# A change to a kernel

A Trainium2 kernel in raw Bass. Each change is traced through the code before it is run; then its result is given, and at the end why.

## The inputs

From the reference program:

~~~python
kernel_name = 'mk_seq_preln_d2_jaxref_r4_b30a8e'
~~~

The reference program's inputs, by name, type and shape:

~~~text
L0_attn_X: float32 [8, 512, 256]
L0_attn_W_Q: float32 [256, 256]
L0_attn_W_K: float32 [256, 256]
L0_attn_W_V: float32 [256, 256]
L0_ffn_Wr: float32 [8, 256]
L0_ffn_br: float32 [8]
L0_ffn_W1: float32 [8, 1024, 256]
L0_ffn_b1: float32 [8, 1024]
L0_ffn_W2: float32 [8, 256, 1024]
L0_ffn_b2: float32 [8, 256]
L1_attn_Wqkv: float32 [768, 256]
L1_attn_Wo: float32 [256, 256]
L1_ffn_wqkv: float32 [2, 256, 1536]
L1_ffn_q_scale: float32 [2, 64]
L1_ffn_k_scale: float32 [2, 64]
L1_ffn_wo: float32 [2, 512, 256]
L1_ffn_ln_g: float32 [2, 256]
L1_ffn_ln_b: float32 [2, 256]
L1_ffn_w1: float32 [2, 256, 1364]
L1_ffn_b1: float32 [2, 1364]
L1_ffn_w2: float32 [2, 682, 256]
L1_ffn_b2: float32 [2, 256]
~~~

## The kernel

This version passes the check below. Parts that the changes do not touch are left out, as marked.

~~~python
from contextlib import ExitStack
import numpy as np
import concourse.bass as bass
from concourse import mybir
F32 = mybir.dt.float32
F32R = mybir.dt.float32r
BF16 = mybir.dt.bfloat16
I32 = mybir.dt.int32
U32 = mybir.dt.uint32
ALU = mybir.AluOpType
ACT = mybir.ActivationFunctionType
AX = mybir.AxisListType.X
P = 128
B, L, D = 8, 512, 256
NT = L // P
DC = D // P
NS = 2
# ... lines 18 to 20 left out
EXPERTS, FF = 8, 1024
# ... lines 22 to 40 left out
        last = chain.mark(dve.bn_stats(stats[:, t, 6 * i:6 * i + 6], src))
# ... lines 42 to 44 left out
        last = tile_stats(dve, chain, parts, stats, t)
# ... lines 46 to 48 left out
        last = chain.mark(dve.bn_aggr(mv[:, t, :], stats[:, t, 0:6 * n]))
# ... lines 50 to 56 left out
def phase_attn0(nc, g):
    with ExitStack() as ctx:
# ... lines 59 to 66 left out
        def sem2(name):
            return [sem(f"{name}{s}") for s in range(NS)]
# ... lines 69 to 78 left out
        qT, kT = stream("qT", [P, DC, L]), stream("kT", [P, DC, L])
# ... lines 80 to 82 left out
        probsT = stream("probsT", [P, NT, P])
# ... lines 84 to 90 left out
        x_in = sem2("x_in")
        dve_chain, var_ready, rstd_ready = sem("dve_chain"), sem2("var_ready"), sem2("rstd_ready")
        xn_ready, xnT_psum, xnT_ready = sem2("xn_ready"), sem2("xnT_psum"), sem2("xnT_ready")
        qk_psum, qk_mults, qk_ready = sem2("qk_psum"), sem2("qk_mults"), sem2("qk_ready")
        v_psum, v_ready = sem2("v_psum"), sem2("v_ready")
        scores_ready, nmax_ready, probs_ready = sem2("scores_ready"), sem2("nmax_ready"), sem2("probs_ready")
        probsT_psum, probsT_ready = sem2("probsT_psum"), sem2("probsT_ready")
        o_psum, x1_ready = sem2("o_psum"), sem2("x1_ready")
        logits_psum, logits_read, kept = sem2("logits_psum"), sem2("logits_read"), sem2("kept")
# ... lines 100 to 120 left out
        with nc.Fori(0, PAIRS) as pair:
            with nc.Block() as block:
# ... lines 123 to 138 left out
                def _(dve):
# ... lines 140 to 159 left out
                    def decayed(s, qt):
# ... lines 161 to 163 left out
                        dve.tensor_tensor(probsT[s][:].rearrange("p a b -> p (a b)"), bank[s][2][:],
# ... lines 165 to 202 left out
                def _(pool):
# ... lines 204 to 208 left out
                    for s in range(NS):
                        for i, dst in enumerate([qT, kT]):
# ... lines 211 to 217 left out
                def _(act):
# ... lines 219 to 229 left out
                    for qt in range(NT):
                        for s in range(NS):
# ... lines 232 to 234 left out
                            act.activation(probs[s][:], bank[s][qt % 2][:], ACT.Exp, bias=nmax[s][:, qt:qt + 1],
                                           accum_out=rsum[s][:, qt:qt + 1]).then_inc(probs_ready[s], 1)
# ... lines 237 to 239 left out
                def _(pe):
# ... lines 241 to 264 left out
                    def scores(s, qt):
# ... lines 266 to 268 left out
                        if qt >= 2:
                            pe.wait_ge(probs_ready[s], qt - 1)
                        for c in range(DC):
                            last = pe.matmul(bank[s][qt % 2][:], qT[s][:, c, qt * P:(qt + 1) * P], kT[s][:, c, :],
                                             start=c == 0, stop=c == DC - 1)
                        last.then_inc(scores_ready[s], 1)
                    def flip(s, qt):
                        pe.wait_ge(probs_ready[s], qt + 1)
                        if qt:
                            pe.wait_ge(probsT_ready[s], qt)
                        for kt in range(NT):
                            last = pe.transpose(bank[s][2][:, (NT - 1 - kt) * P:(NT - kt) * P],
                                                probs[s][:, kt * P:(kt + 1) * P], g.ident[:])
                        last.then_inc(probsT_psum[s], 1)
                    def output(s, qt):
# ... lines 284 to 286 left out
                        for kt in range(NT):
                            last = pe.matmul(bank[s][3][:, 0:D], probsT[s][:, NT - 1 - kt, :], v[s][:, kt, :],
                                             start=kt == 0, stop=kt == NT - 1)
# ... lines 290 to 340 left out
def phase_route(nc, g):
    TE = TILES * EXPERTS
    with ExitStack() as ctx:
# ... lines 344 to 352 left out
        slots_of, ends, base = sb("slots_of", [P, EXPERTS]), sb("ends", [P, EXPERTS]), sb("base", [P, EXPERTS])
# ... lines 354 to 360 left out
        with nc.Block() as block:
# ... lines 362 to 377 left out
            def _(dve):
# ... lines 379 to 400 left out
                step(dve.tensor_tensor(base[:], ends[:], slots_of[:], ALU.subtract))
                step(dve.tensor_scalar(base[:], base[:], float(P), None, ALU.mult))
# ... lines 403 to 409 left out
                step(dve.tensor_tensor(rows[:], rows[:], base[:].unsqueeze(1).to_broadcast([P, TILES, EXPERTS]), ALU.add))
# ... lines 411 to 422 left out
def phase_experts(nc, g):
    with ExitStack() as ctx:
# ... lines 425 to 455 left out
        with nc.Fori(0, SLOT_LOOPS) as loop:
            with nc.Block() as block:
# ... lines 458 to 476 left out
                def _(dve):
# ... lines 478 to 490 left out
                    def rest_w2(j):
                        dve.wait_ge(w2_split, j + 1)
                        low_w2(dve, j, owner[j % 3], slice(FC // 2, FC)).then_inc(w2_rest, 1)
                    def low_units(j):
                        for h in range(2):
                            f = slice(4 * h, 4 * h + 4)
# ... lines 497 to 523 left out
                def _(pool):
                    for j in range(N):
                        e = pool.value_load(g.owner[0:1, bass.ds(loop * N + j, 1)], min_val=0, max_val=EXPERTS - 1)
                        pool.wait_ge(w2_split, j + 1)
                        low_w2(pool, j, e, slice(0, FC // 2)).then_inc(w2_staged, 1)
                @block.scalar
                def _(act):
# ... lines 531 to 536 left out
                    def split(j):
                        if j:
                            act.wait_ge(y_psum, j)
                        for h in range(2):
                            f = slice(4 * h, 4 * h + 4)
# ... lines 542 to 599 left out
            nc.all_engine_barrier(sems_to_clear=sem_range)
H1, DH1 = 16, 16
HG = 4
GROUPS = H1 // HG
HP = H1 // 2
def phase_attn1(nc, g):
    with ExitStack() as ctx:
        def sb(name, shape, dt=F32):
            return ctx.enter_context(nc.sbuf_tensor(f"c_{name}", shape, dt))
        def stream(name, shape, dt=F32):
            return [sb(f"{name}{s}", shape, dt) for s in range(NS)]
        sems = []
        def sem(name):
            sems.append(ctx.enter_context(nc.semaphore(f"c_{name}", num=LOOP_SEMS + len(sems))))
            return sems[-1]
        def sem2(name):
            return [sem(f"{name}{s}") for s in range(NS)]
        QK = 2 * D
        KEYS = NT * (NT + 1) // 2 * P
        w = sb("wqkv1", [P, DC, 3 * D])
        wo = sb("wo1", [P, DC, D])
        rope = sb("rope1", [P, NT, 2, 2, DH1])
        x = stream("cx", [P, NT, D])
        came, yrow = stream("came", [P, NT, D]), stream("yrow", [P, NT, D])
        rowb = stream("rowb", [P, NT], I32)
        probsT = stream("cprobsT", [P, 2, 2, KEYS])
        early = [a[:].rearrange("p c i k -> p (c i k)") for a in probsT]
        xn = [a[:, 0:NT * D].rearrange("p (t n) -> p t n", n=D) for a in early]
        xnT = [a[:, NT * D:NT * D + DC * L].rearrange("p (c l) -> p c l", l=L) for a in early]
        cosed = [a[:, NT * D + DC * L:NT * D + DC * L + QK] for a in early]
        sined = [a[:, NT * D + DC * L + QK:NT * D + DC * L + 2 * QK] for a in early]
        qhl = stream("qhl", [P, H1, 4, DH1], F32R)
        khl = stream("khl", [P, H1, 4, DH1], F32R)
        qT, kT = stream("cqT", [P, HP, L], F32R), stream("ckT", [P, HP, L], F32R)
        v = stream("cv", [P, NT, H1, 2 * DH1])
        raw = stream("raw", [P, NT, GROUPS, P])
        y0 = [a[:, 0:DC].rearrange("p a b n -> p (a b n)").rearrange("p (t n) -> p t n", n=D) for a in raw]
        o, oT = stream("o", [P, NT, D]), xnT
        stats, mv = stream("cstats", [P, NT, 6]), stream("cmv", [P, NT, 2])
        ve, rstd = stream("cve", [P, NT]), stream("crstd", [P, NT])
        rinv = stream("crinv", [P, NT, H1])
        nmax, nmax_hl, nmaxT = sb("cnmax", [P, 2, NT, NS, 2]), sb("nmax_hl", [P, 2, NT, 32], F32R), sb("nmaxT", [32, 2, L], F32R)
        identr = sb("identr", [P, P], F32R)
        bank = [[ctx.enter_context(nc.psum_tensor(f"cbank{s}{i}", [P, L], F32)) for i in range(4)]
                for s in range(NS)]
        score_bank, turned_bank, sum_bank = bank[0][0:3], bank[1][0:3], [bank[s][3] for s in range(NS)]
        c_in, c_set = g.once("c_in"), g.once("c_set")
        y_in = [g.once(f"rows_in{s}") for s in range(NS)]
        x_stored, y_stored = ([g.once(f"{n}_stored{s}") for s in range(NS)] for n in ("x3", "y0"))
        first_in, row_first = g.once("x1_first_in"), g.once("row_first")
        x_in, row_copied = sem2("cx_in"), sem2("row_copied")
        x2_ready, dve_chain, var_ready, rstd_ready = sem2("x2_ready"), sem("c_chain"), sem2("cvar"), sem2("crstd")
        xn_ready, xnT_psum, xnT_ready = sem2("cxn_ready"), sem2("cxnT_psum"), sem2("cxnT_ready")
        qk_psum, v_psum, v_ready = sem2("cqk_psum"), sem2("cv_psum"), sem2("cv_ready")
        turned, rotated, high_ready = sem2("turned"), sem2("rotated"), sem2("high_ready")
        q_split, k_split = sem2("q_split"), sem2("k_split")
        qkT_psum, qkT_ready = sem2("qkT_psum"), sem2("qkT_ready")
# ... lines 657 to 663 stand in the diff
        assert len(sem_range) == len(sems)
        turns = [(s, t) for t in range(NT) for s in range(NS)]
        LAG = 3
        def head(s, c, i):
            return 4 * (c // 2) + (c % 2 ^ s) + 2 * i
        CHUNKS = H1 // 2
        PER_CHUNK = 6
        units = [(c, qt, i, n) for c in range(CHUNKS) for qt, i, n in ((3, 0, 1), (3, 1, 1), (2, 0, 1), (2, 1, 1), (1, 0, 2), (0, 0, 2))]
        pieces = [(c, i, kts) for c in range(CHUNKS) for kts in ((0,), (1,), (3, 2)) for i in range(2)]
        UNITS = len(units)
        assert UNITS == len(pieces) == CHUNKS * PER_CHUNK
        key_start = [sum(NT - j for j in range(kt)) * P for kt in range(NT)]
        MAX_LAG, SCORE_LAG = 3, 11
        rotation = []
        for u in range(UNITS + MAX_LAG):
            if u < UNITS:
                rotation += [("scores", u, s) for s in range(NS)]
            if u >= PER_CHUNK - 1 + MAX_LAG and (u - MAX_LAG) % PER_CHUNK == PER_CHUNK - 1:
                rotation.append(("maxima", (u - MAX_LAG) // PER_CHUNK, 0))
        def score_place(what, u, s=0):
            return score_bank[rotation.index((what, u, s)) % 3]
        def turned_place(j, s):
            return turned_bank[(NS * j + s) % 3]
        def gather(pool, s):
            for t in range(NT):
                pool.indirect_dma_start(yrow[s][:, t, :], None, g.ys_d,
                                        bass.IndirectOffsetOnAxis(ap=rowb[s][:, t:t + 1], axis=0)).then_inc(y_in[s], 16)
        with nc.Block() as block:
            @block.sync
            def _(sp):
                for s in range(NS):
                    sp.dma_start(came[s][:], g.x1_d[s].rearrange("(t p) n -> p t n", p=P)).then_inc(first_in, 16)
                sp.wait_ge(c_set, 1 + NS)
                for s in range(NS):
                    for i, done in enumerate((x_stored[s], y_stored[s])):
                        sp.dma_start(g.x1_d[B + s, i * 2 * P:(i + 1) * 2 * P].rearrange("(p a) n -> p (a n)", p=P),
                                     v[s][:, 0].rearrange("p h d -> p (h d)")).then_inc(done, 16)
                sp.dma_start(w[:], g.Wqkv1T.rearrange("(c p) n -> p c n", p=P)).then_inc(c_in, 16)
                sp.dma_start(rope[:], g.rope1).then_inc(c_in, 16)
                sp.dma_start(wo[:], g.Wo1T.rearrange("(c p) n -> p c n", p=P)).then_inc(c_in, 16)
                for s in range(NS):
                    sp.wait_ge(x_stored[s], 16)
                    sp.wait_ge(y_stored[s], 16)
                sp.wait_ge(first_in, 16 * NS)
                sp.wait_ge(c_in, 48)
            @block.gpsimd
            def _(pool):
                for s in range(NS):
                    pool.tensor_copy(rowb[s][:], g.row_of[:, s * NT:(s + 1) * NT]).then_inc(row_first, 1)
                pool.wait_ge(row_first, NS)
                for s in range(NS):
                    gather(pool, s)
            @block.vector
            def _(dve):
                dve.tensor_copy(identr[:], g.ident[:]).then_inc(c_set, 1)
                for s in range(NS):
                    dve.memset(v[s][:], 0.0).then_inc(c_set, 1)
# ... lines 721 to 725 left out
                    dve.memset(qhl[s][:, :, 2, :].bitcast(F32), 0.0).then_inc(c_set, 1)
                    dve.memset(khl[s][:, :, 2, 2:DH1].bitcast(F32), 0.0).then_inc(c_set, 1)
                    dve.memset(khl[s][:, :, 2, 0:2].bitcast(F32), 1.0).then_inc(c_set, 1)
                dve.memset(nmax_hl[:].bitcast(F32), 0.0).then_inc(c_set, 1)
                dve.wait_ge(c_set, 2 + 5 * NS)
        with nc.Fori(0, PAIRS) as pair:
            with nc.Block() as block:
                @block.sync
                def _(sp):
                    for s in range(NS):
                        sp.wait_ge(x2_ready[s], 1)
                        sp.dma_start(came[s][:], g.x1_d[pair * NS + (NS + s)].rearrange("(t p) n -> p t n", p=P)).then_inc(x_in[s], 16)
                    for c in range(CHUNKS):
                        sp.wait_ge(nmaxT_ready, c + 1)
                        for s in range(NS):
                            for i in range(2):
                                h, row = head(s, c, i), 2 * (2 * s + i)
                                r = 64 * (h % 2) + 2 * DH1
                                sp.dma_start(qT[s][r:r + 2, h // 2, :].bitcast(F32), nmaxT[row:row + 2, c % 2, :].bitcast(F32)).then_inc(nmax_rows[c % 2][s], 16)
                    for s in range(NS):
                        sp.wait_ge(x3_ready[s], NT)
                        sp.dma_start(g.x3_d[pair * NS + s].rearrange("(t p) n -> p t n", p=P), x[s][:]).then_inc(x_stored[s], 16)
                    for s in range(NS):
                        sp.wait_ge(xn_ready[s], 2 * NT)
                        sp.dma_start(g.y_d[0][pair * NS + s].rearrange("(t p) n -> p t n", p=P), y0[s]).then_inc(y_stored[s], 16)
                    for s in range(NS):
                        sp.wait_ge(x_in[s], 16)
                @block.gpsimd
                def _(pool):
                    def power(s, k):
                        pool.wait_ge(var_ready[s], k)
                        pool.tensor_tensor(rstd[s][:], ve[s][:], g.minus_half[:, 0:NT], ALU.pow).then_inc(rstd_ready[s], 1)
                    for s in range(NS):
                        power(s, 1)
                    def low_q(s, t):
                        pool.wait_ge(high_ready[s], 2 * t + 1)
                        src, high = cosed[s][:, 0:D].rearrange("p (h d) -> p h d", d=DH1), qhl[s][:, :, 0, :]
                        pool.tensor_tensor(qhl[s][:, :, 1, :], src, high.bitcast(F32), ALU.subtract).then_inc(q_split[s], 1)
                    for t in range(NT):
                        for s in range(NS):
                            pool.wait_ge(turned[s], 3 * (t + 1))
                            pool.tensor_tensor(cosed[s][:], cosed[s][:], sined[s][:], ALU.add).then_inc(rotated[s], 1)
                            if t or s:
                                low_q(*((s - 1, t) if s else (NS - 1, t - 1)))
                    low_q(NS - 1, NT - 1)
                    for s in range(NS):
                        pool.wait_ge(x2_ready[s], 1)
                        pool.tensor_copy(rowb[s][:], g.row_of[:, bass.ds(pair * (NS * NT) + (NS + s) * NT, NT)]).then_inc(row_copied[s], 1)
                    for s in range(NS):
                        pool.wait_ge(row_copied[s], 1)
                        gather(pool, s)
                    def split_maxima(c):
                        for s in range(NS):
                            pool.wait_ge(nmax_ready[s], PER_CHUNK * (c + 1))
                        if c >= 2:
                            pool.wait_ge(nmaxT_psum, c - 1)
                        src = nmax[:, c % 2].rearrange("p t s i -> p t (s i)")
                        high, low = (nmax_hl[:, c % 2, :, a:2 * NS * 2:2] for a in range(2))
# ... lines 784 to 791 stand in the diff
                def _(dve):
                    chain = Chain(dve, dve_chain)
                    def measure(s, done=0):
                        row_stats(dve, chain, var_ready[s], lambda t: [x[s][:, t, :]], stats[s], mv[s], ve[s], done)
                    def norm(s, k):
                        out = xn[s] if k == 1 else y0[s]
                        for ins in normalised_rows(dve, rstd_ready[s], k, lambda t: [x[s][:, t, :]], mv[s], rstd[s],
                                                   lambda t: [out[:, t, :]]):
                            ins.then_inc(xn_ready[s], 1)
                    def turn(s, t):
                        if t == 1:
                            dve.wait_ge(y_stored[s], pair * 16 + 16)
                        dve.wait_ge(qk_psum[s], t + 1)
                        if t:
                            dve.wait_ge(k_split[s], t)
                            dve.wait_ge(q_split[s], t)
                        def heads(a):
                            return a.rearrange("p (i h d) -> p i h d", i=2, d=DH1)
                        src, out = heads(bank[s][0][:]), heads(sined[s][:])
                        dve.tensor_tensor(heads(cosed[s][:]), src, rope[:, t, :, 0, :].unsqueeze(2).to_broadcast([P, 2, H1, DH1]),
                                          ALU.mult).then_inc(turned[s], 1)
                        for a in range(2):
                            dve.tensor_tensor(out[:, :, :, a::2], src[:, :, :, 1 - a::2],
                                              rope[:, t, :, 1, a::2].unsqueeze(2).to_broadcast([P, 2, H1, DH1 // 2]),
                                              ALU.mult).then_inc(turned[s], 1)
                    def parts(s, t):
                        dve.wait_ge(rotated[s], t + 1)
                        if t:
                            dve.wait_ge(qkT_psum[s], 4 * t)
                        q = cosed[s][:, 0:D].rearrange("p (h d) -> p h d", d=DH1)
                        k = cosed[s][:, D:QK].rearrange("p (h d) -> p h d", d=DH1)
                        twice = [P, H1, 2, DH1]
                        hi = [(qhl[s][:, :, 0::3, :], q), (khl[s][:, :, 0:2, :], k)]
                        for dst, src in hi:
                            dve.tensor_copy(dst, src.unsqueeze(2).to_broadcast(twice)).then_inc(high_ready[s], 1)
                        dve.wait_ge(high_ready[s], 2 * (t + 1))
                        dve.tensor_tensor(khl[s][:, :, 3, :], k, khl[s][:, :, 0, :].bitcast(F32), ALU.subtract).then_inc(k_split[s], 1)
                    def row_max(s, u):
                        c, qt, i, n = units[u]
                        dve.wait_ge(scores_ready[s], u + 1)
                        if u % PER_CHUNK == 0 and c >= 2:
                            dve.wait_ge(nmax_split, c - 1)
                        S = score_place("scores", u, s)[:].rearrange("p (h k) -> p h k", h=n)[:, :, 0:(qt + 1) * P]
                        dve.tensor_reduce(nmax[:, c % 2, qt, s, i:i + n], S, AX, ALU.max, negate=True).then_inc(nmax_ready[s], 1)
                    def outputs(s, i):
                        qt = i
                        dve.wait_ge(raw_psum[s], i + 1)
                        heads = bank[s][i % 2][:].rearrange("p (h d) -> p h d", d=2 * DH1)
                        chain.step(dve.reciprocal(rinv[s][:, qt, :].unsqueeze(2), heads[:, :, DH1:DH1 + 1]))
                        dve.tensor_tensor(o[s][:, qt, :].rearrange("p (h d) -> p h d", d=DH1),
                                          heads[:, :, 0:DH1],
                                          rinv[s][:, qt, :].unsqueeze(2).to_broadcast([P, H1, DH1]), ALU.mult).then_inc(o_ready[s], 1)
                    for s in range(NS):
                        dve.wait_ge(x_stored[s], pair * 16 + 16)
                        dve.wait_ge(y_in[s], pair * (16 * NT) + 16 * NT)
                        dve.tensor_tensor(x[s][:], came[s][:], yrow[s][:], ALU.add).then_inc(x2_ready[s], 1)
                        dve.wait_ge(x2_ready[s], 1)
# ... lines 849 to 856 left out
                    for u in range(UNITS):
# ... lines 858 to 886 left out
                def _(act):
# ... lines 888 to 891 left out
                    def qkT_out(s, t, i):
                        act.wait_ge(qkT_psum[s], 4 * t + i + 1)
                        dst = (qT, kT)[i // 2][s]
# ... lines 895 to 911 left out
                    def exps(s, j):
                        c, i, kts = pieces[j]
                        act.wait_ge(turned_scores[s], j + 1)
                        if j % PER_CHUNK == 0 and c >= 2:
                            act.wait_ge(pv_done[s], 3 * (c - 1))
                        k0, w = key_start[min(kts)], sum((NT - kt) * P for kt in kts)
                        act.activation(probsT[s][:, c % 2, i, k0:k0 + w], turned_place(j, s)[:, 0:w], ACT.Exp).then_inc(probs_ready[s], 1)
                    def raw_out(s, a):
                        act.wait_ge(pv_done[s], 6 * (a + 1))
                        act.activation(raw[s][:, :, a, :], sum_bank[s][:].rearrange("p (a b) -> p a b", b=P), ACT.Copy).then_inc(raw_ready[s], 1)
                    for u in range(UNITS + SCORE_LAG + 3):
                        if (u - MAX_LAG) % PER_CHUNK == PER_CHUNK - 1 and PER_CHUNK <= u - MAX_LAG + 1 <= UNITS:
                            maxima_out((u - MAX_LAG) // PER_CHUNK)
                        j = u - SCORE_LAG
                        for s in range(NS):
                            if 0 <= j < UNITS:
                                exps(s, j)
                        for s in range(NS):
                            if j >= 2 * PER_CHUNK and (j - 2) % (2 * PER_CHUNK) == 0:
                                raw_out(s, (j - 2) // (2 * PER_CHUNK) - 1)
# ... lines 932 to 936 left out
                def _(pe):
# ... lines 938 to 960 left out
                        for i in (2 * which, 2 * which + 1):
                            if 4 * t + i >= 2:
                                pe.wait_ge(qkT_ready[s], 4 * t + i - 1)
                            out = bank[s][2 + i % 2]
                            for a in range(4):
                                p = 4 * (i % 2) + a
                                src = (qhl, khl)[i // 2][s][:, 2 * p:2 * p + 2].rearrange("p h a d -> p (h a d)")
                                last = pe.transpose(out[:, a * P:(a + 1) * P].bitcast(F32R), src, identr[:])
                            last.then_inc(qkT_psum[s], 1)
                    def free_place(what, u, s=0):
                        n = rotation.index((what, u, s))
                        if n >= 3:
                            was, v, r = rotation[n - 3]
                            if was == "scores":
                                pe.wait_ge(nmax_ready[r], v + 1)
                            else:
                                pe.wait_ge(nmaxT_ready, v + 1)
                    def scores(u):
                        c, qt, i0, n = units[u]
                        for s in range(NS):
                            if u == 0:
                                pe.wait_ge(qkT_ready[s], 4 * NT)
                                pe.wait_ge(v_ready[s], NT)
                            free_place("scores", u, s)
                        wide = max(2, qt + 1) * P
                        for i in range(n):
                            for s in range(NS):
                                h = head(s, c, i0 + i)
                                r, p = slice(64 * (h % 2), 64 * (h % 2) + 64), h // 2
                                pe.matmul(score_place("scores", u, s)[:, i * 2 * P:i * 2 * P + wide], qT[s][r, p, qt * P:(qt + 1) * P],
                                          kT[s][r, p, 0:wide], start=True, stop=False)
                            for half in range(2):
                                for s in range(NS):
                                    h = head(s, c, i0 + i)
                                    r = slice(64 * (h % 2), 64 * (h % 2) + 64)
                                    at = i * 2 * P + qt * P
                                    last = pe.matmul(score_place("scores", u, s)[:, at:at + P], g.mask[r, 3 * half, :], g.mask[r, 3 * half + 2, :],
                                                     start=False, stop=half == 1)
                                    if half == 1 and i == n - 1:
                                        last.then_inc(scores_ready[s], 1)
                    def flip_maxima(c):
                        free_place("maxima", c)
                        pe.wait_ge(nmax_split, c + 1)
                        for t in range(NT):
                            last = pe.transpose(score_place("maxima", c)[0:32, t * P:(t + 1) * P].bitcast(F32R), nmax_hl[:, c % 2, t, :], identr[:])
                        last.then_inc(nmaxT_psum, 1)
                    def scores_turned(j):
                        c, i, kts = pieces[j]
                        for s in range(NS):
                            if j % PER_CHUNK == 0:
                                pe.wait_ge(nmax_rows[c % 2][s], 32 * (c // 2 + 1))
                            m = NS * j + s - 3
                            if m >= 0:
                                pe.wait_ge(probs_ready[m % NS], m // NS + 1)
                        for kt in kts:
                            q0 = min(kt, NT - 2)
                            at = 2 * P if kt == NT - 1 else 0
# ... lines 1018 to 1036 stand in the diff
                            for i in range(2):
                                for s in range(NS):
                                    h = head(s, c, i)
                                    r, n = 32 * (h % HG), (NT - kt) * P
                                    last = pe.matmul(sum_bank[s][r:r + 32, kt * P:L], v[s][:, kt, h, :],
                                                     probsT[s][:, c % 2, i, key_start[kt]:key_start[kt] + n],
                                                     start=kt == 0, stop=kt == NT - 1, tile_position=(0, r))
                                    if i == 1 and kt in (0, 1, 3):
                                        last.then_inc(pv_done[s], 1)
                    for s in range(NS):
                        transposes(s)
                    for i in range(len(turns) + LAG):
                        for j, work in enumerate((project, project_v)):
                            if i >= LAG:
                                flip_qk(*turns[i - LAG], j)
                            if i < len(turns):
                                work(*turns[i])
                    for u in range(UNITS + SCORE_LAG + 3):
                        if u < UNITS:
                            scores(u)
                        if (u - MAX_LAG) % PER_CHUNK == PER_CHUNK - 1 and PER_CHUNK <= u - MAX_LAG + 1 <= UNITS:
                            flip_maxima((u - MAX_LAG) // PER_CHUNK)
                        j = u - SCORE_LAG
                        if 0 <= j < UNITS:
                            scores_turned(j)
                        for part in range(3):
                            if j >= 3 and (j - 3 - 2 * part) % PER_CHUNK == 0 and 0 <= j - 3 - 2 * part < UNITS:
                                output((j - 3 - 2 * part) // PER_CHUNK, part)
                    for s in range(NS):
                        for qt in range(NT):
                            pe.wait_ge(raw_ready[s], GROUPS)
                            if qt >= 2:
                                pe.wait_ge(o_ready[s], qt - 1)
                            for i in range(GROUPS):
                                last = pe.transpose(bank[s][qt % 2][:, i * P:(i + 1) * P], raw[s][:, qt, i, :], g.ident[:])
                            last.then_inc(raw_psum[s], 1)
                    for s in range(NS):
                        pe.wait_ge(o_ready[s], NT)
                        for c in range(DC):
                            for t in range(NT):
                                last = pe.transpose(bank[s][2 + c][:, t * P:(t + 1) * P], o[s][:, t, c * P:(c + 1) * P], g.ident[:])
                            last.then_inc(oT_psum[s], 1)
                        pe.wait_ge(oT_ready[s], DC)
                        for t in range(NT):
                            if t >= 2:
                                pe.wait_ge(x3_ready[s], t - 1)
                            for c in range(DC):
                                last = pe.matmul(bank[s][t % 2][:, 0:D], oT[s][:, c, t * P:(t + 1) * P], wo[:, c, :], start=c == 0, stop=c == DC - 1)
                            last.then_inc(wo_psum[s], 1)
            nc.all_engine_barrier(sems_to_clear=sem_range)
        with nc.Block() as block:
            @block.sync
            def _(sp):
                for s in range(NS):
                    sp.wait_ge(x_stored[s], 16 * (PAIRS + 1))
                    sp.wait_ge(y_stored[s], 16 * (PAIRS + 1))
            @block.gpsimd
            def _(pool):
# ... lines 1095 to 1100 left out
UC = (HID + P - 1) // P
def phase_layer(nc, g, layer):
    final = layer == 1
    with ExitStack() as ctx:
# ... lines 1105 to 1119 left out
        def sem2(name):
            return [sem(f"{name}{s}") for s in range(NS)]
# ... lines 1122 to 1142 left out
        qT = [f[:, 0:HP2, :] for f in flipped]
        probsT = [f[:, HP2:UC, :].rearrange("p a (b n) -> p a b n", n=P) for f in flipped]
        kT = stream("kT", [P, HP2, L])
# ... lines 1146 to 1151 left out
        oT, part = paired_streams("oT", [P, HP2, L], "part", [P, DC, L + 1])
        stats, mv = stream("stats", [P, NT, 12]), stream("mv", [P, NT, 2])
        ve, rstd = stream("ve", [P, NT]), stream("rstd", [P, NT])
        UNITS = HP2 * NT
        nmax, rsum, rinv = stream("nmax", [P, UNITS, 2]), stream("rsum", [P, UNITS, 2]), stream("rinv", [P, UNITS, 2])
# ... lines 1157 to 1161 left out
        y_in, yT_psum, yT_ready, yT_split = sem2("y_in"), sem2("yT_psum"), sem2("yT_ready"), sem2("yT_split")
        affine, hT_high, u_done, u_high = sem2("affine"), sem2("hT_high"), sem2("u_done"), sem2("u_high")
        qkv_psum, squared, v_ready, summed = sem2("qkv_psum"), sem2("squared"), sem2("v_ready"), sem2("summed")
        rooted, inv_ready, turned, added = sem2("rooted"), sem2("inv_ready"), sem2("turned"), sem2("added")
        q_rotated, k_rotated = sem2("q_rotated"), sem2("k_rotated")
        qkT_psum, qkT_ready = sem2("qkT_psum"), sem2("qkT_ready")
        scores_ready, nmax_ready, probs_ready, normed = sem2("scores"), sem2("nmax_r"), sem2("probs_r"), sem2("normed")
        rinv_ready = sem2("rinv_ready")
        pT_psum, pT_ready, pv_done, oT_ready = sem2("pT_psum"), sem2("pT_ready"), sem2("pv_done"), sem2("oT_ready")
        wo_psum, y1_ready, shifted = sem2("wo_psum"), sem2("y1_ready"), sem2("shifted")
        chain_sem, var_ready, rstd_ready, hn_ready = sem("chain"), sem2("var"), sem2("rstd_r"), sem2("hn_ready")
        biased, hT_psum, hT_ready = sem2("biased"), sem2("hT_psum"), sem2("hT_ready")
        ag_psum, gate_ready, u_ready = sem2("ag_psum"), sem2("gate_ready"), sem2("u_ready")
        w2_psum, y2_ready, x_in, xadded = sem2("w2_psum"), sem2("y2_ready"), sem2("x_in"), sem2("xadded")
# ... lines 1176 to 1198 left out
        with nc.Block() as block:
            @block.sync
            def _(sp):
# ... lines 1202 to 1206 left out
                for s in range(NS):
                    sp.dma_start(g.y_d[layer][B + s].rearrange("(p a) n -> p (a n)", p=DH2), kT[s][0:DH2].rearrange("p a b -> p (a b)"))\
# ... lines 1209 to 1217 left out
            def _(dve):
                for s in range(NS):
                    dve.memset(yT[s][:, 1, 0:1].bitcast(F32), 0.0)
                    dve.memset(kT[s][:], 0.0).then_inc(w_set, 1)
# ... lines 1222 to 1237 left out
        def turn_of(pair, first):
            with nc.Block() as block:
# ... lines 1240 to 1260 left out
                def _(pool):
                    def add(s, t, j):
                        cols = slice(j * INNER, (j + 1) * INNER)
# ... lines 1264 to 1290 left out
                    for u in range(UNITS):
# ... lines 1292 to 1309 left out
                def _(dve):
# ... lines 1311 to 1343 left out
                    def invert_sums(s, u):
                        dve.wait_ge(probs_ready[s], 2 * (u + 1))
                        dve.reciprocal(rinv[s][:, u, :], rsum[s][:, u, :]).then_inc(rinv_ready[s], 1)
                    for s in range(NS):
                        dve.memset(part[s][:, 1, 0:1].bitcast(F32), 0.0).then_inc(yT_split[s], 1)
                        for c in range(DC):
                            dve.wait_ge(yT_ready[s], c + 1)
                            dve.tensor_tensor(part[s][:, c, c:L + c], bank[s][c][:, 0:L], yT[s][:, c, c:L + c].bitcast(F32), ALU.subtract)\
# ... lines 1352 to 1363 left out
                    for u in range(UNITS + 1):
# ... lines 1365 to 1367 left out
                        for s in range(NS):
                            if u < UNITS:
# ... lines 1370 to 1389 left out
                    def low_rows(s):
                        for c in range(DC):
                            dve.wait_ge(hT_high[s], c + 1)
                            dve.tensor_tensor(yT[s][:, c, 1:L + 1], hT[s][:, c, 1:L + 1], part[s][:, c, 1:L + 1].bitcast(F32), ALU.subtract)\
# ... lines 1394 to 1432 left out
                def _(act):
# ... lines 1434 to 1437 left out
                    def qT_out(s, t):
                        act.wait_ge(qkT_psum[s], 2 * t + 1)
                        act.activation(qT[s][:, :, t * P:(t + 1) * P], bank[s][3][:].rearrange("p (a b) -> p a b", b=P), ACT.Copy)\
                           .then_inc(qkT_ready[s], 1)
                    def kT_out(s, t):
                        act.wait_ge(qkT_psum[s], 2 * t + 2)
                        src = bank[s][kT_bank(t)][:].rearrange("p (a b) -> p a b", b=P)
                        act.activation(kT[s][:, :, t * P:(t + 1) * P], src, ACT.Copy).then_inc(qkT_ready[s], 1)
# ... lines 1446 to 1472 left out
                    def exps(s, u):
# ... lines 1474 to 1478 left out
                        for h in range(2):
                            act.activation(probs[s][:, u % 3, h, 0:n], bank[s][u % 2][:, 2 * P * h:2 * P * h + n], ACT.Exp,
                                           bias=nmax[s][:, u, h:h + 1], accum_out=rsum[s][:, u, h:h + 1]).then_inc(probs_ready[s], 1)
                    def pT_out(s, u):
                        act.wait_ge(pT_psum[s], u + 1)
                        if u >= 2:
                            act.wait_ge(pv_done[s], u - 1)
                        if units[s][u][1]:
                            act.activation(probsT[s][:, u % 2].rearrange("p a b -> p (a b)"), bank[s][2][:], ACT.Copy).then_inc(pT_ready[s], 1)
                        else:
                            act.activation(probsT[s][:, u % 2, 0:4:2, :], bank[s][2][:].rearrange("p (a b) -> p a b", b=P)[:, 0:4:2, :], ACT.Copy)\
                               .then_inc(pT_ready[s], 1)
                    def oT_out(s, i):
                        cp, w = i // NT, i % NT
                        act.wait_ge(pv_done[s], 2 * (i + 1))
                        act.activation(oT[s][:, 2 * cp:2 * cp + 2, w * P:(w + 1) * P], bank[s][3][:, 0:2 * P].rearrange("p (a b) -> p a b", b=P),
                                       ACT.Copy).then_inc(oT_ready[s], 1)
                    for u in range(UNITS + 3):
                        for s in range(NS):
                            if u < UNITS:
                                exps(s, u)
                        for s in range(NS):
                            if 2 <= u < UNITS + 2:
# ... lines 1502 to 1504 left out
                    def high_rows(s):
                        for c in range(DC):
                            act.wait_ge(affine[s], c + 1)
                            act.activation(part[s][:, c, 1:L + 1], hT[s][:, c, 1:L + 1], ACT.Copy).then_inc(hT_high[s], 1)
# ... lines 1509 to 1528 left out
                def _(pe):
# ... lines 1530 to 1538 left out
                    def project(s, t, i):
# ... lines 1540 to 1545 left out
                        for c in range(DC):
                            last = product(bank[s][i][:], [a[:, c, t * P:(t + 1) * P] for a in (yT[s], part[s])],
# ... lines 1548 to 1558 left out
                    def scores(u, streams=range(NS)):
                        for s in streams:
# ... lines 1561 to 1565 left out
                            if u >= 2:
                                pe.wait_ge(probs_ready[s], 2 * (u - 1))
                        for h in range(2):
                            for s in streams:
                                cp, w, half = units[s][u]
                                k0, n = (w - 1, 2) if w else (0, 1)
                                r, p = slice(DH2 * half, DH2 * (half + 1)), 2 * cp + h
                                pe.matmul(bank[s][u % 2][:, 2 * P * h:2 * P * h + n * P], qT[s][r, p, w * P:(w + 1) * P],
                                          kT[s][r, p, k0 * P:(k0 + n) * P], start=True, stop=False)
                            for part in range(2):
                                for s in streams:
                                    cp, w, half = units[s][u]
                                    n = 2 if w else 1
                                    r = slice(DH2 * half, DH2 * (half + 1))
                                    last = pe.matmul(bank[s][u % 2][:, 2 * P * h:2 * P * h + n * P], g.mask[r, 3 * part, :],
                                                     g.mask[r, 3 * part + 3 - n:3 * part + 3, :].rearrange("p a b -> p (a b)"),
                                                     start=False, stop=part == 1)
                                    if h == 1 and part == 1:
# ... lines 1584 to 1595 left out
                    def output(u):
# ... lines 1597 to 1602 left out
                        for h in range(2):
                            for k in range(n):
                                for s in range(NS):
                                    half = units[s][u][2]
                                    head = (2 * (2 * cp + h) + half) * DH2
                                    last = pe.matmul(bank[s][3][DH2 * half:DH2 * (half + 1), h * P:(h + 1) * P], v[s][:, k0 + k, head:head + DH2],
                                                     probsT[s][:, u % 2, 2 * h + k, :], start=k == 0, stop=k == n - 1, tile_position=(0, DH2 * half))
                                    if h == 1 and k == n - 1:
                                        last.then_inc(pv_done[s], 1)
                    def hidden(s, c):
# ... lines 1613 to 1615 left out
                        for i in range(2):
                            for k in range(DC):
                                last = product(bank[s][2 * (c % 2) + i][0:r, :], [w1[a][:, k, i * HID + c * P:i * HID + c * P + r] for a in (1, 0)],
                                               [a[:, k, 1:L + 1] for a in (part[s], yT[s])], k == 0, k == DC - 1)
# ... lines 1620 to 1629 left out
                    for u in range(UNITS + 3):
                        if 2 <= u < UNITS:
# ... lines 1632 to 1634 left out
                        for s in range(NS):
                            if 2 <= u < UNITS + 2:
                                flip(s, u - 2)
                    def attended(s, t):
                        if t == 0:
                            pe.wait_ge(oT_ready[s], UNITS // 2)
# ... lines 1641 to 1691 left out
def shape_tables():
# ... lines 1693 to 1714 left out
    half = np.arange(0, dh, 2, dtype=f)
    invf = (f(1.0) / f(10000.0) ** (half / f(dh))).astype(f)
    fr = (np.arange(L, dtype=f)[:, None] * invf[None, :]).astype(f)
    fr = np.concatenate([fr, fr], axis=-1)
    base = ((half + f(0.4 * dh)) / f(1.4 * dh)).astype(f)
    power = ((np.arange(L, dtype=f) - f(L // 2)) / f(window // 2)).astype(f)
    sc = (base[None, :] ** power[:, None]).astype(f)
# ... lines 1722 to 1733 left out
    t["mask"] = np.concatenate([masks, np.roll(masks, P // 2, axis=0)], axis=1).astype(f)
    return {k: np.ascontiguousarray(v) for k, v in t.items()}
def build(nc, g):
    with g.ctx:
        g.ident, g.shift = g.keep("ident", [P, P]), g.keep("shift", [P, 2, P])
        g.mask, g.minus_half = g.keep("mask", [P, 6, P], BF16), g.keep("minus_half", [P, 2 * H2])
# ... lines 1740 to 1747 left out
        with nc.sbuf_tensor("mask_f32", [P, 6, P], F32) as mask_f32, nc.Block() as block:
# ... lines 1749 to 1753 left out
            def _(dve):
                dve.wait_ge(tables_in, 48)
                dve.tensor_copy(g.mask[:], mask_f32[:]).then_inc(tables_in, 1)
# ... lines 1757 to 1773 left out
def kernel(**inputs):
# ... lines 1775 to 1783 left out
    laid_out = {
# ... lines 1785 to 1795 left out
        "ident_d": tables["ident"], "shift_d": tables["shift"], "mask_d": tables["mask"],
# ... lines 1797 to 1810 left out
~~~

## The check

Each version is built for the chip and then run in the instruction-level simulator with its race detector on. The run must end, and the outputs must be finite and agree with the reference within bounds. A version can fail by a data race, a semaphore race, a deadlock, NaN or inf, wrong values, a read of memory that it has not written, or a refusal by the build. The simulator fills memory that was never written with NaN and refuses most reads of bytes that still belong to an earlier tile.

## Change 1, to the kernel above

~~~diff
--- before.py
+++ after.py
@@ -657,7 +657,7 @@
         scores_ready, nmax_ready, probs_ready = sem2("cscores"), sem2("cnmax_r"), sem2("cprobs_r")
         nmax_high, nmax_split, nmaxT_psum, nmaxT_ready = sem("nmax_high"), sem("nmax_split"), sem("nmaxT_psum"), sem("nmaxT_ready")
         nmax_rows = [sem2(f"nmax_rows{i}") for i in range(2)]
-        turned_scores, pv_done, o_ready = sem2("turned_scores"), sem2("pv_done"), sem2("o_ready")
+        turned_scores, banned_out, pv_done, o_ready = sem2("turned_scores"), sem2("banned_out"), sem2("pv_done"), sem2("o_ready")
         oT_psum, oT_ready, raw_ready, raw_psum = sem2("oT_psum"), sem2("oT_ready"), sem2("raw_ready"), sem2("raw_psum")
         wo_psum, x3_ready = sem2("wo_psum"), sem2("x3_ready")
         sem_range = range(sems[0].num, sems[-1].num + 1)
@@ -784,8 +784,20 @@
                         pool.tensor_copy(high, src).then_inc(nmax_high, 1)
                         pool.wait_ge(nmax_high, c + 1)
                         pool.tensor_tensor(low, src, high.bitcast(F32), ALU.subtract).then_inc(nmax_split, 1)
-                    for c in range(CHUNKS):
-                        split_maxima(c)
+                    def ban_keys(s, c, part):
+                        pool.wait_ge(probs_ready[s], PER_CHUNK * c + 2 * (part + 1))
+                        for kt in ((0,), (1,), (2, 3))[part]:
+                            diagonal = probsT[s][:, c % 2, :, key_start[kt]:key_start[kt] + P]
+                            pool.affine_select(diagonal, diagonal, [[0, 2], [1, P]], ALU.is_ge, 0.0, base=0, channel_multiplier=-1)\
+                                .then_inc(banned_out[s], 1)
+                    for u in range(UNITS + SCORE_LAG + 1):
+                        c, k = divmod(u - PER_CHUNK, PER_CHUNK)
+                        if k == 0 and c < CHUNKS:
+                            split_maxima(c)
+                        j = u - SCORE_LAG
+                        if j >= 1 and j % 2 and j < UNITS:
+                            for s in range(NS):
+                                ban_keys(s, j // PER_CHUNK, j % PER_CHUNK // 2)
                     for s in range(NS):
                         power(s, 2)
                 @block.vector
@@ -1018,19 +1030,13 @@
                             for s in range(NS):
                                 h = head(s, c, i)
                                 r, p = slice(64 * (h % 2), 64 * (h % 2) + 64), h // 2
-                                pe.matmul(turned_place(j, s)[:, at - (kt - q0) * P:at + (NT - kt) * P], kT[s][r, p, kt * P:(kt + 1) * P],
-                                          qT[s][r, p, q0 * P:L], start=True, stop=False)
-                            for half in range(2):
-                                for s in range(NS):
-                                    h = head(s, c, i)
-                                    r = slice(64 * (h % 2), 64 * (h % 2) + 64)
-                                    last = pe.matmul(turned_place(j, s)[:, at:at + P], g.mask[r, 3 * half, :], g.mask[r, 3 * half + 1, :],
-                                                     start=False, stop=half == 1)
-                                    if half == 1 and kt == kts[-1]:
-                                        last.then_inc(turned_scores[s], 1)
+                                last = pe.matmul(turned_place(j, s)[:, at - (kt - q0) * P:at + (NT - kt) * P], kT[s][r, p, kt * P:(kt + 1) * P],
+                                                 qT[s][r, p, q0 * P:L], start=True, stop=True)
+                                if kt == kts[-1]:
+                                    last.then_inc(turned_scores[s], 1)
                     def output(c, part):
                         for s in range(NS):
-                            pe.wait_ge(probs_ready[s], PER_CHUNK * c + 2 * (part + 1))
+                            pe.wait_ge(banned_out[s], NT * c + (1, 2, 4)[part])
                             if part == 0 and c % 2 == 0 and c:
                                 pe.wait_ge(raw_ready[s], c // 2)
                         for kt in ((0,), (1,), (2, 3))[part]:
~~~

### Trace

**Step 1. The hunks in order.**
- Hunk 1 (semaphores): adds the pair `banned_out`, made by `sem2` between `turned_scores` and `pv_done`. It falls inside `sem_range`.
- Hunk 2 (Pool): replaces `for c in range(CHUNKS): split_maxima(c)` with a loop over `u` that interleaves `split_maxima` and the new `ban_keys`. It touches `probsT`, `nmax`, `nmax_hl`, `nmax_high`, `nmax_split`, `probs_ready` and `banned_out`.
- Hunk 3 (PE, `scores_turned`): drops the two mask matmuls per key tile. The score matmul becomes `start=True, stop=True` and carries `turned_scores`.
- Hunk 4 (PE, `output`): the wait on `probs_ready[s]` becomes a wait on `banned_out[s]` at `NT * c + (1, 2, 4)[part]`.

**Step 2. Semaphores.** `sem` numbers each one `LOOP_SEMS + len(sems)`, and the new pair is created before `sem_range` is formed. The assert `len(sem_range) == len(sems)` therefore holds, and the barrier clears the pair on every trip. The Trainium skill's overview gives 256 semaphores per core. `LOOP_SEMS` is in left-out lines, so the total cannot be formed; growth is two.

**Step 3. Turned scores without the mask.** Does anything in the bank depend on the removed matmuls? `pieces` uses `(0,)`, `(1,)` and `(3, 2)`.
- For `kt=3`: `at=256`, `q0=2`, and columns 128:384 are written.
- For `kt=2`: `at=0`, and columns 0:256 are written.

The second overwrites 128:256 with the right product and leaves the data in 256:384. The PSUM page of the Trainium skill says `first_mm` clears bits and not data, so 256:384 survives. ACT reads `w=384` columns, all of them written. The increment sits on the matmul with `kt == kts[-1]`, and matmuls complete in program order, so both products are covered. The two streams use different places, `(NS * j + s) % 3`. Bank reuse is still held by `pe.wait_ge(probs_ready[m % NS], m // NS + 1)`.

**Step 4. Exp of banned scores.** Can it become inf? The maxima come from the masked scores, so a banned entry can exceed its row maximum. Heads have 16 dimensions and the rows are normalised, so a gap near 88 looks unlikely. Printed lines do not bound it further.

**Step 5. `ban_keys` arithmetic.** The starts are `key_start = [0, 512, 896, 1152]`, and `KEYS = 1280`. `diagonal` is `[128, 2, 128]`; its last slice ends at 1280, which is in bounds. The pattern gives `q - p`, kept where it is at least 0. The partition is the key and the free index is the query, so that is causal. Both operands are fp32 in SBUF, so Pool touches no PSUM.

**Step 6. `ban_keys` counts.** First trip: `j=1` at `u=12` gives `c=0`, `part=0`, and waits for `probs_ready` 2, meaning pieces 0 and 1 are done. `j=3` waits for 4. `j=5` waits for 6 and issues two selects. `banned_out` then reads 1, 2, 4. A middle trip, `j=25`: `c=4`, `part=0`, waits for 26, and raises it to 17 = 4·4+1. Last: `j=47` at `u=58`, inside `range(60)`, raises it to 32 = 4·7+4. `output` asks for exactly these values. ACT's reuse of a half waits for `pv_done[s]` at `3 * (c - 1)`, which follows the bans on that half. These counts close.

**Step 7. `split_maxima` trips.** `c, k = divmod(u - PER_CHUNK, PER_CHUNK)` with `PER_CHUNK = 6`.
- `u=6`: (0, 0), calls `split_maxima(0)`.
- `u=12`: (1, 0). `u=48`: (7, 0). `u=54`: (8, 0), refused by `c < CHUNKS`.
- `u=0`: `divmod(-6, 6)` is (-1, 0). The guard is `k == 0 and c < CHUNKS`, and -1 < 8 holds.

Is there a lower bound? None is printed; PE and ACT use `PER_CHUNK <= u - MAX_LAG + 1`, but this loop has no such term. So `split_maxima(-1)` is emitted before any other split.

**Step 8. What `split_maxima(-1)` does.** `pool.wait_ge(nmax_ready[s], PER_CHUNK * (c + 1))` asks for 0 and passes at once. The `c >= 2` wait is skipped. `src = nmax[:, c % 2]` is `nmax[:, 1]`, since -1 % 2 is 1. The only printed writer of `nmax` is `row_max`, and it writes half 1 only from chunk 1, units 6 to 11. Could set-up fill it? The wait `c_set, 2 + 5 * NS` counts `identr`, `nmax_hl` and five per-stream writes: `v`, one `qhl`, two `khl`, and one in left-out lines. `nmax` is a single tensor and has no place in that count. On the first pair, Pool's `tensor_copy(high, src)` therefore reads bytes unwritten by this phase: never written, or an earlier phase's tensor. Could DVE reach chunk 1 first? Pool reaches this copy right after the two gathers, with nothing held on scores, while DVE must first go through six units per stream. The likely order has the read first.

**Step 9. Further damage.** The extra call raises `nmax_high` and `nmax_split` to 1. `flip_maxima(0)` waits for `nmax_split` at 1, so PE may transpose `nmax_hl[:, 0]` while Pool is still writing it. Pool's own wait for `nmax_high` is one behind as well. DVE's first write of `nmax[:, 1]` is ordered by nothing against Pool's stray read. These are data races, and each is met later than the stray read.

**Step 10. Deadlock.** `split_maxima(c)` at `u=6c+6` precedes PE's flip at `u=6c+8`, and bans lag behind their scores. Extra increments only loosen waits. No cycle appears.

**Step 11. Weighing.** The bans and PE counts hold. The negative `divmod` trip is built on every schedule, and its first effect is a read of `nmax[:, 1]` before its first write. The races of step 9 rank second and would be what surfaces if stale bytes were let through. The forecast is a refused read of unwritten or stale memory.

Verdict before the run: it reads memory that it has not written, or goes out of bounds (chance of passing: 3 in 100).

### Result

The version read memory that it had not written, or went out of bounds.

~~~text
RuntimeError: Attempt to read data for sbuf tensor c_cnmax (id: 125) accessed memory that's potentially conflicting with
  - m_w2_low (line 426, 
~~~

## Trying a fix

Steps 7 and 8 found it: `split_maxima(-1)` reads `nmax[:, 1]` too early. The message's `c_cnmax` (id 125) is that tensor; `m_w2_low`, with line 426, likely names an earlier tensor whose bytes it overlaps. The message is cut there.

~~~diff
--- before.py
+++ after.py
@@ -793,5 +793,5 @@
                     for u in range(UNITS + SCORE_LAG + 1):
                         c, k = divmod(u - PER_CHUNK, PER_CHUNK)
-                        if k == 0 and c < CHUNKS:
+                        if k == 0 and 0 <= c < CHUNKS:
                             split_maxima(c)
                         j = u - SCORE_LAG
~~~

The lower bound drops only the call at `u = 0`, so splits run for `c` 0 to 7 and `nmax_high` and `nmax_split` again count one per chunk. The bans stay as they are: `banned_out` reaches 1, 2 and 4 per chunk. Waits are now tighter, yet `split_maxima(c)` at `6c + 6` still precedes the flip at `6c + 8`. What remains is an unmasked exponential that overflows or a hidden race in left-out lines; both look unlikely. Chance of passing: 88 in 100.

The patched version passed the check.

The run confirms that the lower bound was all that this version lacked for the check; the patched version was not run on a chip. It cures the fault, since the call for chunk -1 is no longer emitted, and it adds no wait. Nothing of the change is given up: the bans and the unmasked score matmuls stay. No other printed guard shows the slip. Overflow is excluded only for the inputs run.

## Why change 1 failed

The rule is the check's own: the simulator refuses most reads of bytes that still belong to an earlier tile, this one among them. Before the change, `range(CHUNKS)` gave no negative index, and each split waited for its chunk's maxima. A chip would not refuse the read; there the extra `nmax_split` could let PE transpose unfinished maxima. How often is not settled: `free_place("maxima", 0)` still waits for `nmax_ready[1]` at 8, which gives Pool some time.

The trace in hindsight. The trace's forecast was right, by the right cause: steps 7 and 8 decided it, and both hold. The result speaks to step 8's doubt between never-written bytes and another tensor's: the message names `m_w2_low`, so some bytes are likely another tensor's. Line 426, if it counts this file's lines, falls among the left-out lines of `phase_experts`, and the message is cut there. Recounted: calls at `u` = 0, 6, 12 to 48; `banned_out` 1, 2, 4, then 17 and 32; `key_start` 0, 512, 896, 1152. Step 4 rested on an estimate, and the semaphore total in step 2 on left-out lines; the patched version keeps both and passed. The races of step 9 hang on the extra call, so the patched version does not have them; no run showed them.

To carry over. When a plain loop is folded into a lagged one through `divmod(u - lag, n)`, evaluate the trips with `u` below the lag: Python's floor division gives a negative quotient, and a guard that tests only the remainder and an upper bound can let such a trip through, so the guard needs a lower bound or the loop must start at the lag.
